# A change to a kernel

A Trainium2 kernel in raw Bass. Each change is traced through the code before it is run; then its result is given, and at the end why.

## The inputs

From the reference program:

~~~python
kernel_name = 'mk_lm_tower_d1_tok_ids256_r4_2d59cb'
~~~

The reference program's inputs, by name, type and shape:

~~~text
x: int32 [8, 1024]
L0_tok_turns: float32 [50257, 4]
L0_tok_poly_coeffs: float32 [4, 5, 64]
L0_attn_Wq: float32 [64, 512]
L0_attn_bq: float32 [512]
L0_attn_Wk: float32 [64, 512]
L0_attn_bk: float32 [512]
L0_attn_Wv: float32 [64, 512]
L0_attn_bv: float32 [512]
L0_attn_Wo: float32 [512, 64]
L0_attn_bo: float32 [64]
L0_ffn_ln1_w: float32 [64]
L0_ffn_ln2_w: float32 [64]
L0_ffn_wq: float32 [64, 64]
L0_ffn_wk: float32 [32, 64]
L0_ffn_wv: float32 [32, 64]
L0_ffn_wo: float32 [64, 64]
L0_ffn_router_w: float32 [8, 64]
L0_ffn_w1: float32 [8, 170, 64]
L0_ffn_w2: float32 [8, 64, 170]
L0_ffn_w3: float32 [8, 170, 64]
~~~

## The kernel

This version passes the check below. Parts that the changes do not touch are left out, as marked.

~~~python
import math
from contextlib import ExitStack
import concourse.bass as bass
from concourse import mybir
ALU = mybir.AluOpType
ACT = mybir.ActivationFunctionType
AX = mybir.AxisListType.X
F32 = mybir.dt.float32
BF16 = mybir.dt.bfloat16
I32 = mybir.dt.int32
P = 128
B, S, D = 8, 1024, 64
NT = B * S // P
TB = S // P
VOCAB, TURNS, DEGS = 50257, 4, 5
H = 8
NHEADS = B * H
PHI = (1.0 + math.sqrt(5.0)) / 2.0
C1 = PHI * math.sqrt(2.0) * 51.85
C2 = math.pi / PHI
ROUND = 1.5 * 2.0 ** 23
QSCALE = 1618.0 / (8.0 * 3.0)
EXPSCALE = 3.0 / (1618.0 * PHI * PHI)
TURN = C1 / (2.0 * math.pi)
EPS = 1e-5
def wait(eng, s, v):
    if not isinstance(v, int) or v > 0:
        eng.wait_ge(s, v)
def held(eng, s, v):
    if not isinstance(v, int) or v > 0:
        eng.wait_ge(s, v)
        eng.nop(nofuse=True)
def embed(nc, ident, hres, xT_dram, wvo, ids, turns, coeffs, Wv, bv, Wo, bo):
    with ExitStack() as ctx:
        def sb(name, shape, dt=F32):
            return ctx.enter_context(nc.sbuf_tensor(name, shape, dt))
        def sem(name):
            return ctx.enter_context(nc.semaphore(name))
# ... lines 39 to 63 left out
        ps_a = ctx.enter_context(nc.psum_tensor("ps_a", [P, 2, 512], F32))
        ps_e = ctx.enter_context(nc.psum_tensor("ps_e", [P, 2, 512], F32))
        ps_x = ctx.enter_context(nc.psum_tensor("ps_x", [P, 2, 1024], F32))
# ... lines 67 to 77 left out
        def _(sp):
            sp.dma_start(ids_i[:], ids.rearrange("b (t p) -> (b t) p", p=P)).then_inc(ids_in, 16)
            sp.dma_start(wv1[0:D, :], Wv).then_inc(w_in, 16)
            sp.dma_start(wv1[D:D + 1, :], bv.rearrange("(a n) -> a n", a=1)).then_inc(w_in, 16)
            sp.dma_start(wo_h[:], Wo.rearrange("(h d) o -> d h o", d=D)).then_inc(w_in, 16)
            sp.dma_start(bo_all[:], bo.partition_broadcast(P)).then_inc(w_in, 16)
            sp.wait_ge(zeroed, 2)
            for j in range(4):
                sp.dma_start(coef4[32 * j:32 * j + TURNS * DEGS, j * D:(j + 1) * D],
                             coeffs.rearrange("t d o -> (t d) o")).then_inc(coef_in, 16)
            for b in range(B):
                sp.wait_ge(nT_sb, b + 1)
                sp.dma_start(xT_dram[:, b * S:(b + 1) * S], xT[:, b % 2, :]).then_inc(nT_out[b % 2], 16)
            for n in nT_out:
                sp.wait_ge(n, 16 * B // 2)
        @block.gpsimd
        def _(pool):
            nc.gpsimd.memset(coef4[:], 0.0).then_inc(zeroed, 1)
            nc.gpsimd.memset(pw[:], 0.0).then_inc(zeroed, 1)
            pool.wait_ge(idx_ok, 1)
            for t in range(NT):
                nc.gpsimd.indirect_dma_start(
                    out=base[:, t, :], out_offset=None, in_=turns[:, :],
                    in_offset=bass.IndirectOffsetOnAxis(ap=idx[:, t:t + 1], axis=0)).then_inc(got, 16)
        @block.scalar
        def _(act):
            act.wait_ge(got, 16 * NT)
            nc.scalar.activation(mag[:], base[:], ACT.Abs).then_inc(magn, 1)
            nc.scalar.activation(sgn[:], base[:], ACT.Sign).then_inc(magn, 1)
            for g in range(NT // 4):
                act.wait_ge(pT, g + 1)
                if g >= 2:
                    act.wait_ge(emb, g - 1)
                nc.scalar.activation(pwT[:, g % 2, :], ps_a[:, g % 2, 0:P], ACT.Copy).then_inc(pT_sb, 1)
            act.wait_ge(wT, 1)
            nc.scalar.activation(wvT[:, 0:4, :], ps_x[0:D, 0, 0:4 * (D + 1)].rearrange("p (h c) -> p h c", h=4),
                                 ACT.Copy).then_inc(wT_sb, 1)
            nc.scalar.activation(wvT[:, 4:8, :], ps_x[0:D, 1, 0:4 * (D + 1)].rearrange("p (h c) -> p h c", h=4),
                                 ACT.Copy).then_inc(wT_sb, 1)
            act.wait_ge(wm, 1)
            nc.scalar.activation(wvo[:], ps_a[0:D + 1, 0, :], ACT.Copy).then_inc(wm_sb, 1)
            act.wait_ge(ln, 3)
            nc.scalar.activation(sq[:], cen[:], ACT.Square).then_inc(sqd, 1)
            act.wait_ge(ln, 5)
            nc.scalar.activation(std[:], var[:], ACT.Sqrt).then_inc(rooted, 1)
            for b in range(B):
                act.wait_ge(nT, b + 1)
                if b >= 2:
                    act.wait_ge(nT_out[b % 2], 16 * (b // 2))
                nc.scalar.activation(xT[:, b % 2, :], ps_x[0:D, b % 2, :], ACT.Copy).then_inc(nT_sb, 1)
        @block.vector
        def _(dve):
            dve.wait_ge(ids_in, 16)
            nc.vector.tensor_copy(ids_f[:], ids_i[:]).then_inc(idf, 1)
            dve.wait_ge(idT, 1)
            nc.vector.tensor_copy(idx[:], ps_a[:, 0, 0:NT]).then_inc(idx_ok, 1)
            dve.wait_ge(magn, 2)
            nc.vector.tensor_scalar(rnd[:], mag[:], ROUND, -ROUND, ALU.add, ALU.add).then_inc(trunc, 1)
            dve.wait_ge(trunc, 1)
            nc.vector.tensor_tensor(over[:], rnd[:], mag[:], ALU.is_gt).then_inc(trunc, 1)
            dve.wait_ge(trunc, 2)
            nc.vector.tensor_tensor(rnd[:], rnd[:], over[:], ALU.subtract).then_inc(trunc, 1)
            dve.wait_ge(trunc, 3)
            dve.wait_ge(zeroed, 2)
            pv = pw[:, :, 0:TURNS * DEGS].rearrange("p n (t d) -> p n t d", d=DEGS)
            nc.vector.memset(pv[:, :, :, 0], 1.0).then_inc(pows, 1)
            nc.vector.tensor_tensor(pv[:, :, :, 1], rnd[:], sgn[:], ALU.mult).then_inc(pows, 1)
            dve.wait_ge(pows, 2)
            for d in range(2, DEGS):
                nc.vector.tensor_tensor(pv[:, :, :, d], pv[:, :, :, d - 1], pv[:, :, :, 1], ALU.mult).then_inc(pows, 1)
                dve.wait_ge(pows, d + 1)
            for e in range(NT // 8):
                dve.wait_ge(emb, 2 * e + 2)
                nc.vector.tensor_copy(hres[:, 8 * e:8 * e + 8, :],
                                      ps_e[:, e % 2, :].rearrange("p (t d) -> p t d", d=D)).then_inc(emb_sb, 1)
            dve.wait_ge(emb_sb, NT // 8)
            nc.vector.tensor_reduce(s1[:], hres[:], AX, ALU.add).then_inc(ln, 1)
            dve.wait_ge(ln, 1)
            nc.vector.tensor_scalar(mean[:], s1[:], 1.0 / D, None, ALU.mult).then_inc(ln, 1)
            dve.wait_ge(ln, 2)
            nc.vector.tensor_tensor(cen[:], hres[:], mean[:].unsqueeze(2).to_broadcast([P, NT, D]),
                                    ALU.subtract).then_inc(ln, 1)
            dve.wait_ge(w_in, 64)
            nc.vector.tensor_tensor(hres[:], hres[:], bo_all[:].unsqueeze(1).to_broadcast([P, NT, D]),
                                    ALU.add)
            dve.wait_ge(sqd, 1)
            nc.vector.tensor_reduce(s2[:], sq[:], AX, ALU.add).then_inc(ln, 1)
            dve.wait_ge(ln, 4)
            nc.vector.tensor_scalar(var[:], s2[:], 1.0 / D, EPS, ALU.mult, ALU.add).then_inc(ln, 1)
            dve.wait_ge(rooted, 1)
            nc.vector.reciprocal(rstd[:], std[:]).then_inc(ln, 1)
            dve.wait_ge(ln, 6)
            for b in range(B):
                if b >= 2:
                    dve.wait_ge(nT, b - 1)
                nc.vector.tensor_tensor(xn[:, b % 2], cen[:, TB * b:TB * b + TB, :],
                                        rstd[:, TB * b:TB * b + TB].unsqueeze(2).to_broadcast([P, TB, D]),
                                        ALU.mult).then_inc(normed, 1)
        @block.tensor
        def _(pe):
            pe.wait_ge(idf, 1)
            nc.tensor.transpose(ps_a[:, 0, 0:NT], ids_f[:], ident[0:NT, 0:NT]).then_inc(idT, 1)
            pe.wait_ge(w_in, 64)
            for h in range(H):
                mm = nc.tensor.transpose(ps_x[0:D, h // 4, (h % 4) * (D + 1):(h % 4 + 1) * (D + 1)],
                                         wv1[:, h * D:(h + 1) * D], ident[0:D + 1, 0:D + 1])
            mm.then_inc(wT, 1)
            pe.wait_ge(coef_in, 64)
            pe.wait_ge(pows, DEGS)
            pe.wait_ge(idx_ok, 1)
            for g in range(NT // 4):
                if g >= 2:
                    pe.wait_ge(pT_sb, g - 1)
                nc.tensor.transpose(ps_a[:, g % 2, 0:P], pw[:, 4 * g:4 * g + 4, :].rearrange("p t c -> p (t c)"),
                                    ident[:]).then_inc(pT, 1)
                pe.wait_ge(pT_sb, g + 1)
                if g >= 4:
                    pe.wait_ge(emb_sb, g // 2 - 1)
                o = (g % 2) * 4 * D
                nc.tensor.matmul(ps_e[:, (g // 2) % 2, o:o + 4 * D], pwT[:, g % 2, :], coef4[:],
                                 start=True, stop=True).then_inc(emb, 1)
            pe.wait_ge(wT_sb, 2)
            for h in range(H):
                mm = nc.tensor.matmul(ps_a[0:D + 1, 0, h * D:(h + 1) * D], wvT[:, h, :], wo_h[:, h, :],
                                      start=True, stop=True)
            mm.then_inc(wm, 1)
            for b in range(B):
                pe.wait_ge(normed, b + 1)
                if b >= 2:
                    pe.wait_ge(nT_sb, b - 1)
                for t in range(TB):
                    mm = nc.tensor.transpose(ps_x[0:D, b % 2, t * P:(t + 1) * P], xn[:, b % 2, t, :], ident[:])
                mm.then_inc(nT, 1)
def lattice(nc, ident, hres, xT_dram, wvo, Wq, bq, Wk, bk):
    RING = 8
    with ExitStack() as ctx:
        def sb(name, shape, dt=F32):
            return ctx.enter_context(nc.sbuf_tensor(name, shape, dt))
        def sem(name):
            return ctx.enter_context(nc.semaphore(name))
# ... lines 218 to 221 left out
        kT = sb("kT", [P, 2, S])
        vo = sb("vo", [P, TB, D])
        mag = sb("mag2", [P, 4, 512])
        wgt = sb("wgt", [P, 4, 512])
        att = sb("att", [P, 2, TB, S])
        nturn = sb("nturn", [P, TB, S], BF16)
        ag = sb("ag", [P, 2 * TB, 512])
        work = sb("work", [P, RING, 512])
        sinb = sb("sinb", [P, RING, 512])
        mx = sb("mx", [P, 2, 2 * TB])
        nb = sb("nb", [P, 2, TB])
        ssum = sb("ssum", [P, TB])
        rs = sb("rs", [P, TB])
        negI = sb("negI", [P, P], BF16)
        halfpi = sb("halfpi", [P, 1])
        banks = ctx.enter_context(nc.psum_tensor("banks", [P, 7, 512], F32))
        outp = ctx.enter_context(nc.psum_tensor("outp", [P, 512], F32))
        names = ("consts loadq loadv projd qk_sb vald v_sb qk mags rounded kept factor filtered bias expd "
                 "recip weights weights2 turned xpose squared gauss agd cosd acd nned sined tmul summed av outd").split()
        (consts, loadq, loadv, projd, qk_sb, vald, v_sb, qk, mags, rounded, kept, factor, filtered, bias,
         expd, recip, weights, weights2, turned, xpose, squared, gauss, agd, cosd, acd, nned, sined, tmul, summed,
         av, outd) = (sem("l_" + n) for n in names)
        NTILE = 2 * TB
        NX = 2 * NTILE
        STEPS = 44
        SCORE = [5, 7, 9, 11] + list(range(12, 24))
        ABS, RND, KEEP, FACT, FILT = (1, 1, 2, 2, 3)
        PROJ, VAL = 18, 25 + STEPS
        EXP = STEPS + 3
        GAUSS = STEPS + 12
        SINE = STEPS + 28
        AV = [SINE + 6 + 8 * k // 5 for k in range(NTILE)]
        OUT = AV[-1] + 1
        EV = 2
        PACE = 2
        TURNS = EXP + 3
        DVE_ROWS = (TB // 2 - 1, TB - 1)
        block = ctx.enter_context(nc.Block())
        def over_heads(eng, iteration):
            iteration(0, 0)
            iteration(1, 1)
            with eng.Fori(1, NHEADS // 2 - 1) as i:
                iteration(2 * i, 0)
                iteration(2 * i + 1, 1)
            for t in range(NHEADS - 2, NHEADS + 2):
                iteration(t, t % 2)
        def stages(t, par, s):
            for stage in (2, 1, 0):
                g = t - stage
                if not isinstance(g, int) or 0 <= g < NHEADS:
                    yield g, (par - stage) % 2, s + STEPS * stage
        def score_bank(n):
            return banks[:, n % 4]
        def gauss_bank(d):
            return banks[:, 4 + d % 3]
        def sine_bank(k):
            return banks[:, 3 + k % 4]
        @block.sync
        def _(sp):
            def tokens(t):
                return xT_dram[:, bass.ds((t // H) * S, S)]
            def load_q(t):
                wait(sp, projd, 2 * t)
                h = t % H
                sp.dma_start(xq[0:D, :], tokens(t)).then_inc(loadq, 16)
                sp.dma_start(wqk[0:D, 0:D], Wq[:, bass.ds(h * D, D)]).then_inc(loadq, 16)
                sp.dma_start(wqk[0:D, D:P], Wk[:, bass.ds(h * D, D)]).then_inc(loadq, 16)
                sp.dma_start(wqk[D:D + 1, 0:D], bq.rearrange("(a n) -> a n", a=1)[:, bass.ds(h * D, D)]).then_inc(loadq, 16)
                sp.dma_start(wqk[D:D + 1, D:P], bk.rearrange("(a n) -> a n", a=1)[:, bass.ds(h * D, D)]).then_inc(loadq, 16)
            def load_v(t):
                wait(sp, vald, t)
                sp.dma_start(xv[0:D, :], tokens(t)).then_inc(loadv, 16)
            load_q(0)
            load_q(1)
            load_v(0)
            with sp.Fori(2, NHEADS) as t:
                load_q(t)
                load_v(t - 1)
            load_v(NHEADS - 1)
        @block.gpsimd
        def _(pool):
            nc.gpsimd.memset(xq[D:D + 1, :], 1.0).then_inc(consts, 1)
            pool.wait_ge(consts, 1)
            nc.gpsimd.memset(xv[D:D + 1, :], 1.0).then_inc(consts, 1)
            pool.wait_ge(consts, 2)
            nc.gpsimd.memset(negI[:], 0.0).then_inc(consts, 1)
            pool.wait_ge(consts, 3)
            nc.gpsimd.affine_select(out=negI[:], in_=negI[:], compare_op=ALU.not_equal, fill=-1.0,
                                    base=0, pattern=[[-1, P]], channel_multiplier=1).then_inc(consts, 1)
            nc.gpsimd.memset(halfpi[:], math.pi / 2).then_inc(consts, 1)
            pool.wait_ge(consts, 5)
            nc.gpsimd.memset(qT[D:P], 0.0).then_inc(consts, 1)
            pool.wait_ge(consts, 6)
            nc.gpsimd.memset(kT[D:P], 0.0).then_inc(consts, 1)
            def iteration(t, par):
                for s in range(STEPS):
                    for g, p, a in stages(t, par, s):
                        k = a - SINE - 5
                        if 0 <= k < NTILE:
                            wait(pool, tmul, NTILE * g + k + 1)
                            nc.gpsimd.tensor_tensor(sinb[:, k % RING], sinb[:, k % RING], work[:, k % RING],
                                                    ALU.add).then_inc(summed, 1)
                        j = a - EXP - 1
                        if 0 <= j < TB and j not in DVE_ROWS:
                            held(pool, recip, TB * g + j + 1)
                            nc.gpsimd.tensor_scalar(att[:, p, j], att[:, p, j], rs[:, j:j + 1], TURN,
                                                    ALU.mult, ALU.mult).then_inc(weights, 1)
            over_heads(pool, iteration)
        @block.scalar
        def _(act):
            act.wait_ge(consts, 7)
            def projections(g, p, c):
                wait(act, projd, 2 * g + c + 1)
                if c == 0:
                    wait(act, qk, NTILE * (g - 1))
                cols = slice(c * 512, (c + 1) * 512)
                nc.scalar.activation(qT[0:D, p, cols], outp[0:D], ACT.Copy, scale=QSCALE).then_inc(qk_sb, 1)
                nc.scalar.activation(kT[0:D, p, cols], outp[D:P], ACT.Copy).then_inc(qk_sb, 1)
            projections(0, 0, 0)
            projections(0, 0, 1)
            def iteration(t, par):
                for s in range(STEPS):
                    for c in range(2):
                        if s == PROJ + EV + 2 * c and (not isinstance(t, int) or t + 1 < NHEADS):
                            projections(t + 1, 1 - par, c)
                    for g, p, a in stages(t, par, s):
                        if a == VAL + EV:
                            wait(act, vald, g + 1)
                            wait(act, av, NTILE * g)
                            nc.scalar.activation(vo[:], outp[:].rearrange("p (t d) -> p t d", d=D),
                                                 ACT.Copy, scale=1.0 / TURN).then_inc(v_sb, 1)
                        j = a - EXP
                        if 0 <= j < TB:
                            wait(act, bias, TB * g + j + 1)
                            nc.scalar.activation(att[:, p, j], att[:, p, j], ACT.Exp,
                                                 bias=nb[:, p, j:j + 1], scale=EXPSCALE,
                                                 accum_out=ssum[:, j:j + 1]).then_inc(expd, 1)
                        k = a - SINE - 1
                        if 0 <= k < NTILE:
                            wait(act, xpose, NX * g + NTILE + k + 1)
                            if k < RING:
                                wait(act, agd, NTILE * (g + 1) - RING + k + 1)
                            else:
                                wait(act, summed, NTILE * g + k - RING + 1)
                            nc.scalar.activation(work[:, k % RING], sine_bank(k), ACT.Sin,
                                                 bias=halfpi[:, 0:1], scale=-C2 / TURN).then_inc(cosd, 1)
                        k = a - SINE - 3
                        if 0 <= k < NTILE:
                            wait(act, nned, NTILE * g + k + 1)
                            wait(act, av, NTILE * g + k - RING + 1)
                            nc.scalar.activation(sinb[:, k % RING], sine_bank(k), ACT.Sin,
                                                 scale=2.0 * math.pi * (1.0 - 2.0 ** -22)).then_inc(sined, 1)
                    for g, p, a in stages(t, par, s):
                        d = a - GAUSS - 1
                        if 0 <= d < NTILE:
                            wait(act, xpose, NX * g + d + 1)
                            if d < RING:
                                wait(act, summed, NTILE * g - RING + d + 1)
                            else:
                                wait(act, agd, NTILE * g + d - RING + 1)
                            nc.scalar.activation(work[:, d % RING], gauss_bank(d), ACT.Square,
                                                 scale=1.0 / TURN).then_inc(squared, 1)
                    for g, p, a in stages(t, par, s):
                        if a - ABS in SCORE:
                            n = SCORE.index(a - ABS)
                            wait(act, qk, NTILE * g + n + 1)
                            wait(act, kept, NTILE * g + n - 3)
                            nc.scalar.activation(mag[:, n % 4], score_bank(n), ACT.Abs).then_inc(mags, 1)
                    for g, p, a in stages(t, par, s):
                        d = a - GAUSS - 1
                        if 0 <= d < NTILE:
                            wait(act, squared, NTILE * g + d + 1)
                            nc.scalar.activation(work[:, d % RING], work[:, d % RING], ACT.Exp,
                                                 scale=-1.0 / PHI).then_inc(gauss, 1)
            over_heads(act, iteration)
        @block.vector
        def _(dve):
            def iteration(t, par):
                for s in range(STEPS):
                    for g, p, a in stages(t, par, s):
                        k = a - SINE - 2
                        if 0 <= k < NTILE:
                            wait(dve, cosd, NTILE * g + k + 1)
                            nc.vector.tensor_tensor(work[:, k % RING], sine_bank(k), work[:, k % RING],
                                                    ALU.mult).then_inc(acd, 1)
# ... lines 407 to 411 left out
                        if a == OUT:
                            wait(dve, av, NTILE * (g + 1))
                            hv = hres[:, bass.ds((g // H) * TB, TB), :]
                            nc.vector.tensor_tensor(hv, outp[:].rearrange("p (t d) -> p t d", d=D), hv,
                                                    ALU.add).then_inc(outd, 1)
                        j = a - EXP - 1
                        if 0 <= j < TB:
                            wait(dve, expd, TB * g + j + 1)
                            nc.vector.reciprocal(rs[:, j:j + 1], ssum[:, j:j + 1]).then_inc(recip, 1)
                        if a - RND in SCORE:
                            n = SCORE.index(a - RND)
                            wait(dve, mags, NTILE * g + n + 1)
                            wait(dve, filtered, NTILE * g + n - 3)
                            nc.vector.tensor_scalar(wgt[:, n % 4], mag[:, n % 4], 1.0 / 6.0, ROUND,
                                                    ALU.add, ALU.add).then_inc(rounded, 1)
                        if a - KEEP in SCORE:
                            n = SCORE.index(a - KEEP)
                            wait(dve, rounded, NTILE * g + n + 1)
                            nc.vector.scalar_tensor_tensor(wgt[:, n % 4], wgt[:, n % 4], ROUND, mag[:, n % 4],
                                                           ALU.subtract, ALU.is_gt).then_inc(kept, 1)
                    for g, p, a in stages(t, par, s):
                        if a - FACT in SCORE:
                            n = SCORE.index(a - FACT)
                            wait(dve, kept, NTILE * g + n + 1)
                            nc.vector.tensor_scalar(wgt[:, n % 4], wgt[:, n % 4], PHI, None,
                                                    ALU.add).then_inc(factor, 1)
                        d = a - GAUSS - 2
                        if 0 <= d < NTILE:
                            wait(dve, gauss, NTILE * g + d + 1)
                            nc.vector.tensor_tensor(ag[:, d], gauss_bank(d), work[:, d % RING],
                                                    ALU.mult).then_inc(agd, 1)
                        j = a - EXP - 1
                        if j in DVE_ROWS:
                            wait(dve, recip, TB * g + j + 1)
                            nc.vector.tensor_scalar(att[:, p, j], att[:, p, j], rs[:, j:j + 1], TURN,
                                                    ALU.mult, ALU.mult).then_inc(weights2, 1)
                        j = a - TURNS
                        if 0 <= j < TB:
                            if j in DVE_ROWS:
                                wait(dve, weights2, 2 * g + j // 4 + 1)
                            else:
                                wait(dve, weights, (TB - 2) * g + j + 1 - j // 4)
                            wait(dve, nned, NTILE * g)
                            nc.vector.tensor_scalar(nturn[:, j], att[:, p, j], ROUND, -ROUND,
                                                    ALU.add, ALU.add).then_inc(turned, 1)
                    for g, p, a in stages(t, par, s):
                        if a - FILT in SCORE:
                            n = SCORE.index(a - FILT)
                            u, c = n // 2, n % 2
                            wait(dve, factor, NTILE * g + n + 1)
                            wait(dve, filtered, NTILE * g + n)
                            wait(dve, xpose, NX * (g - 1))
                            dve.nop(nofuse=True)
                            nc.vector.tensor_tensor_reduce(
                                att[:, p, u, c * 512:(c + 1) * 512], wgt[:, n % 4], score_bank(n), 1.0,
                                mx[:, p, n - 1:n] if c else -3.0e38, ALU.mult, ALU.max,
                                mx[:, p, n:n + 1]).then_inc(filtered, 1)
                        if a - FILT - 1 in SCORE and SCORE.index(a - FILT - 1) % 2 == 1:
                            n = SCORE.index(a - FILT - 1)
                            u = n // 2
                            wait(dve, filtered, NTILE * g + n + 1)
                            nc.vector.tensor_scalar(nb[:, p, u:u + 1], mx[:, p, n:n + 1], -EXPSCALE, None,
                                                    ALU.mult).then_inc(bias, 1)
            over_heads(dve, iteration)
        @block.tensor
        def _(pe):
            pe.wait_ge(consts, 7)
            def project(g, c):
                wait(pe, loadq, 80 * (g + 1))
                if c == 0:
                    wait(pe, outd, g - 2)
                else:
                    wait(pe, qk_sb, 4 * g + 2)
                nc.tensor.matmul(outp[:], wqk[:], xq[:, c * 512:(c + 1) * 512], start=True, stop=True).then_inc(projd, 1)
            project(0, 0)
            project(0, 1)
            def fill(g, p, bank, kt, half):
                wait(pe, weights, (TB - 2) * g + (TB // 2 - 1) * (half + 1))
                wait(pe, weights2, 2 * g + half + 1)
                for i in range(4):
                    mm = nc.tensor.matmul(bank[:, i * P:(i + 1) * P],
                                          att[:, p, 4 * half + i, kt * P:(kt + 1) * P], ident[:],
                                          is_transpose=True, start=(i == 0), stop=(i == 3), skip_group_check=True)
                mm.then_inc(xpose, 1)
            def iteration(t, par):
                for s in range(STEPS):
                    for g, p, a in stages(t, par, s):
                        k = a - SINE - 3
                        if 0 <= k < NTILE:
# ... lines 501 to 507 left out
                            mm.then_inc(nned, 1)
                        if a in SCORE:
                            n = SCORE.index(a)
                            if n < 2:
                                wait(pe, qk_sb, 4 * (g + 1))
# ... lines 513 to 538 left out
                        if a in AV:
                            k = AV.index(a)
                            wait(pe, summed, NTILE * g + k + 1)
                            if k == 0:
# ... lines 543 to 563 left out
NH, NKV, HD = 4, 2, 16
NE, HID = 8, 170
NC = -(-NE * HID // P)
PAIRS = [(e, j) for e in range(NE) for j in range(HID * e // P, (HID * (e + 1) - 1) // P + 1)]
LAG = 2
EPS_RMS = 1e-6
def causal(nc, ident, hres, x2, wqk4, wvT, woT, ln1, cosT, sinT):
    with ExitStack() as ctx:
        def sb(name, shape, dt=F32):
            return ctx.enter_context(nc.sbuf_tensor(name, shape, dt))
        UNITS = [(qt, h) for qt in range(TB) for h in range(NH)]
        NU = len(UNITS)
# ... lines 576 to 585 left out
        one = sb("c_one", [P, P], BF16)
# ... lines 587 to 602 left out
        sc = ctx.enter_context(nc.psum_tensor("c_sc", [P, 2, S], F32))
        pt = ctx.enter_context(nc.psum_tensor("c_pt", [P, 3, 512], F32))
        yp = ctx.enter_context(nc.psum_tensor("c_yp", [P, 512], F32))
        names = ("w_in consts wmul ln sqd rooted scaled xT xT_sb proj cosd sind roped pt_done pt_sb sc_done vd v_sb "
                 "maxed expd yd summed spread recip ynorm wo_add").split()
        (w_in, consts, wmul, ln, sqd, rooted, scaled, xT, xT_sb, proj, cosd, sind, roped, pt_done, pt_sb, sc_done,
         vd, v_sb, maxed, expd, yd, summed, spread, recip, ynorm, wo_add) = (ctx.enter_context(nc.semaphore("c_" + n)) for n in names)
        TURN_AT, APPLY_AT = 2, 3
        NORM_AT = APPLY_AT
        YT_AT, WO_AT = APPLY_AT + 2, APPLY_AT + 4
        PIECES = {9: "x", 13: "p0", 15: "p1", 17: "p2", 19: "p3", 21: "v"}
        SEQUENCE = [x for n in range(NU) for x in [n] + ([PIECES[n]] if n in PIECES else [])]
        SLOT = {kind: i % 2 for i, kind in enumerate(PIECES.values())}
        assert all(SEQUENCE.index(kind) % 2 == s for kind, s in SLOT.items()) and len(SEQUENCE) % 2 == 0
        def score_slot(n):
            return SEQUENCE.index(n) % 2
        def parts(n):
            return UNITS[n][0] // 4 + 1
        def uses(first, last):
            o = []
            for n in range(NU if not last else APPLY_AT + 5):
                m = n - TURN_AT
                if (m >= 0 and not last) or (m < 0 and not first):
                    o += [("g", m, g) for g in range(parts(m % NU))]
                if n == YT_AT and not first:
                    o += [("y", 0), ("y", 1)]
                if n == WO_AT and not first:
                    o += [("w",)]
            return o
        RING = uses(False, False)
        FIRST, LAST = uses(True, False), uses(False, True)
        NR = len(RING)
        SHORT = NR - len(FIRST)
        assert NR % 3 == 0
        def use(b, what):
            if isinstance(b, int):
                return FIRST.index(what) + 1 if b == 0 else NR * b - SHORT + (LAST if b == B else RING).index(what) + 1
            return NR * b - SHORT + RING.index(what) + 1
        def bank(b, what):
            k = use(b, what) if isinstance(b, int) else RING.index(what) + 1 - SHORT
            return pt[:, k % 3]
        def turned(b, n, g=None):
            g = parts(n) - 1 if g is None else g
            over = n + TURN_AT >= NU
            return (b + 1, ("g", n - NU, g)) if over else (b, ("g", n, g))
        def at(b, n, lag):
            return (b, n - lag) if n >= lag else (b - 1, n - lag + NU)
        def steps(b):
            return APPLY_AT + 5 if isinstance(b, int) and b == B else NU
        def pieces(b):
            return not isinstance(b, int) or b + 1 < B
        def exists(b):
            return not isinstance(b, int) or 0 <= b < B
        def over_batches(eng, body):
            body(0, 0)
            with eng.Fori(1, B // 2) as i:
                body(2 * i - 1, 1)
                body(2 * i, 0)
            body(B - 1, (B - 1) % 2)
            body(B, B % 2)
        block = ctx.enter_context(nc.Block())
        @block.sync
        def _(sp):
            for dst, src in ((wqk[:], wqk4), (wv[:], wvT), (wo[:], woT), (cs[:], cosT), (sn[:], sinT),
                             (lnw[:], ln1.rearrange("(p a) -> p a", a=1))):
                sp.dma_start(dst, src).then_inc(w_in, 16)
            sp.wait_ge(w_in, 96)
        @block.gpsimd
        def _(pool):
            for tile, fill, n in ((mask, -1e30, 0), (one, 1.0, 2)):
                nc.gpsimd.memset(tile[:], 0.0).then_inc(consts, 1)
                pool.wait_ge(consts, n + 1)
                nc.gpsimd.affine_select(out=tile[:], in_=tile[:],
                                        compare_op=ALU.is_ge if tile is mask else ALU.not_equal, fill=fill,
                                        base=0, pattern=[[-1, P]], channel_multiplier=1).then_inc(consts, 1)
            nc.gpsimd.memset(own[:], 1.0).then_inc(consts, 1)
            for n, (base, sign) in enumerate(((0, 1), (31, -1))):
                pool.wait_ge(consts, 5 + n)
                nc.gpsimd.affine_select(out=own[:], in_=own[:], compare_op=ALU.is_ge, fill=0.0, base=base,
                                        pattern=[[-32 * sign, NH]], channel_multiplier=sign).then_inc(consts, 1)
            pool.wait_ge(consts, 7)
            def rope(b, par):
                held(pool, sind, 2 * b + 1)
                nc.gpsimd.tensor_tensor(q_r[:], q_r[:], q_s[:], ALU.add).then_inc(summed, 1)
                held(pool, summed, b + 1)
                for h in range(NH):
                    nc.gpsimd.tensor_scalar(q_h[:, par, h], q_r[:], own[:, h:h + 1], 1.0,
                                            ALU.mult, ALU.mult).then_inc(spread, 1)
                held(pool, sind, 2 * b + 2)
                nc.gpsimd.tensor_tensor(k_r[:, par], k_r[:, par], k_s[:], ALU.add).then_inc(roped, 1)
            rope(0, 0)
            def body(b, par):
                if exists(b - 1):
                    held(pool, pt_sb, use(b, ("w",)))
                    xv = x2[:, bass.ds((b - 1) * TB, TB), :]
                    hv = hres[:, bass.ds((b - 1) * TB, TB), :]
                    nc.gpsimd.tensor_tensor(hv, hv, xv, ALU.add).then_inc(wo_add, 1)
                if pieces(b):
                    rope(b + 1, 1 - par)
            over_batches(pool, body)
        @block.scalar
        def _(act):
            act.wait_ge(ln, 3)
            nc.scalar.activation(sq[:], x2[:], ACT.Square).then_inc(sqd, 1)
            act.wait_ge(ln, 5)
            nc.scalar.activation(std[:], var[:], ACT.Sqrt).then_inc(rooted, 1)
            act.wait_ge(ln, 7)
            nc.scalar.activation(sq[:], x2[:], ACT.Square).then_inc(sqd, 1)
            act.wait_ge(ln, 9)
            nc.scalar.activation(rms[:], ms[:], ACT.Sqrt).then_inc(rooted, 1)
            def tokens_out(b):
                wait(act, xT, b + 1)
                wait(act, proj, 4 * b)
                wait(act, vd, b)
                nc.scalar.activation(xsT[:], sc[0:D, SLOT["x"]], ACT.Copy).then_inc(xT_sb, 1)
            def values_out(b, par):
                wait(act, vd, b + 1)
                nc.scalar.activation(v[:, par], sc[:, SLOT["v"], 0:TB * NKV * HD], ACT.Copy).then_inc(v_sb, 1)
            tokens_out(0)
            values_out(0, 0)
            def body(b, par):
                for n in range(steps(b)):
                    if exists(b):
                        wait(act, maxed, NU * b + n + 1)
                        if n >= 4 or exists(b - 1):
                            wait(act, pt_done, use(*turned(*at(b, n, 4))))
                        w = (UNITS[n][0] + 1) * P
                        nc.scalar.activation(pr[:, n % 4, 0:w], sc[:, score_slot(n), 0:w], ACT.Exp,
                                             bias=nm[:, par, n:n + 1], scale=1.0,
                                             accum_out=sm[:, par, n:n + 1]).then_inc(expd, 1)
                    if pieces(b) and PIECES.get(n) == "x":
                        tokens_out(b + 1)
                    if pieces(b) and PIECES.get(n) == "v":
                        values_out(b + 1, 1 - par)
            over_batches(act, body)
        @block.vector
        def _(dve):
            dve.wait_ge(w_in, 96)
            nc.vector.tensor_scalar(wqk[:, 0:2], wqk[:, 0:2], lnw[:, 0:1], 1.0 / math.sqrt(HD),
                                    ALU.mult, ALU.mult).then_inc(wmul, 1)
            nc.vector.tensor_scalar(wqk[:, 2:4], wqk[:, 2:4], lnw[:, 0:1], None, ALU.mult).then_inc(wmul, 1)
            nc.vector.tensor_scalar(wv[:], wv[:], lnw[:, 0:1], None, ALU.mult).then_inc(wmul, 1)
            nc.vector.tensor_reduce(s1[:], hres[:], AX, ALU.add).then_inc(ln, 1)
            dve.wait_ge(ln, 1)
            nc.vector.tensor_scalar(mean[:], s1[:], 1.0 / D, None, ALU.mult).then_inc(ln, 1)
            dve.wait_ge(ln, 2)
            nc.vector.tensor_tensor(x2[:], hres[:], mean[:].unsqueeze(2).to_broadcast([P, NT, D]),
                                    ALU.subtract).then_inc(ln, 1)
            dve.wait_ge(sqd, 1)
            nc.vector.tensor_reduce(s2[:], sq[:], AX, ALU.add).then_inc(ln, 1)
            dve.wait_ge(ln, 4)
            nc.vector.tensor_scalar(var[:], s2[:], 1.0 / D, EPS, ALU.mult, ALU.add).then_inc(ln, 1)
            dve.wait_ge(rooted, 1)
            nc.vector.reciprocal(rstd[:], std[:]).then_inc(ln, 1)
# ... lines 757 to 759 left out
            dve.wait_ge(sqd, 2)
            nc.vector.tensor_reduce(s2[:], sq[:], AX, ALU.add).then_inc(ln, 1)
            dve.wait_ge(ln, 8)
            nc.vector.tensor_scalar(ms[:], s2[:], 1.0 / D, EPS_RMS, ALU.mult, ALU.add).then_inc(ln, 1)
            dve.wait_ge(rooted, 2)
            nc.vector.reciprocal(rinv[:], rms[:]).then_inc(ln, 1)
            dve.wait_ge(ln, 10)
            def scale_tokens(b):
                wait(dve, xT, b)
                nc.vector.tensor_tensor(xs[:], x2[:, bass.ds(b * TB, TB), :],
                                        rinv[:, bass.ds(b * TB, TB)].unsqueeze(2).to_broadcast([P, TB, D]),
                                        ALU.mult).then_inc(scaled, 1)
            def table(b, par, i):
                dst, tab, done = ((q_r[:], cs, cosd), (q_s[:], sn, sind), (k_r[:, par], cs, cosd),
                                  (k_s[:], sn, sind))[i]
                wait(dve, proj, 4 * b + i + 1)
                wait(dve, roped, b)
                nc.vector.tensor_tensor(dst, sc[:, SLOT["p%d" % i]], tab[:], ALU.mult).then_inc(done, 1)
# ... lines 778 to 780 left out
            def body(b, par):
                for n in range(steps(b)):
# ... lines 783 to 813 left out
                    if n == WO_AT and exists(b - 1):
                        wait(dve, pt_done, use(b, ("w",)))
                        xv = x2[:, bass.ds((b - 1) * TB, TB), :]
                        nc.vector.tensor_tensor(xv, bank(b, ("w",)).rearrange("p (t d) -> p t d", d=D), xv,
                                                ALU.add).then_inc(pt_sb, 1)
            over_batches(dve, body)
        @block.tensor
        def _(pe):
            pe.wait_ge(wmul, 3)
            pe.wait_ge(consts, 7)
            def freed(b, item):
                if isinstance(item, int):
                    wait(pe, expd, NU * b + item + 1)
                else:
                    s, count = {"x": (xT_sb, b + 1), "p0": (cosd, 2 * b + 1), "p1": (sind, 2 * b + 1),
                                "p2": (cosd, 2 * b + 2), "p3": (sind, 2 * b + 2), "v": (v_sb, b + 1)}[item]
                    wait(pe, s, count)
# ... lines 831 to 850 left out
            PREPARE = list(PIECES.values())
# ... lines 852 to 924 left out
def experts(nc, ident, hres, x3, router, w1T, w3T, w2T, ln2, out):
    with ExitStack() as ctx:
        def sb(name, shape, dt=F32):
            return ctx.enter_context(nc.sbuf_tensor(name, shape, dt))
# ... lines 929 to 952 left out
        hp = ctx.enter_context(nc.psum_tensor("e_hp", [P, 3, 2, 512], F32))
        op = ctx.enter_context(nc.psum_tensor("e_op", [P, 2, 512], F32))
        names = ("w_in ranked wmul rm sqd rooted scaled xTd xT_sb logit routed lexp hpd silud hhd opd woutd added "
                 "out_dma wsplit xsplit").split()
        (w_in, ranked, wmul, rm, sqd, rooted, scaled, xTd, xT_sb, logit, routed, lexp, hpd, silud, hhd, opd, woutd,
         added, out_dma, wsplit, xsplit) = (ctx.enter_context(nc.semaphore("e_" + n)) for n in names)
        NU = 2 * NC
        NR = 22
        DOWN = [2 * ((HID * (e + 1) - 1) // P) + 1 + LAG for e in range(NE)]
        WEIGH = [n + 1 for n in DOWN]
        PIECES = {4: "x", 8: "l"}
        SEQUENCE = [x for n in range(NU) for x in [n] + ([PIECES[n]] if n in PIECES else [])]
        SLOT = {x: i % 3 for i, x in enumerate(SEQUENCE)}
        assert len(SEQUENCE) % 3 == 0
        def at(b, n, table):
            for e, m in enumerate(table):
                if m % NU == n:
                    yield (b - m // NU, e)
        def exists(b):
            return not isinstance(b, int) or 0 <= b < B
        def steps(b):
            return max(WEIGH) % NU + 1 if isinstance(b, int) and b == B else NU
        def pieces(b):
            return not isinstance(b, int) or b + 1 < B
        def over_batches(eng, body):
            body(0, 0)
            with eng.Fori(1, B // 2) as i:
                body(2 * i - 1, 1)
                body(2 * i, 0)
            body(B - 1, (B - 1) % 2)
            body(B, B % 2)
# ... lines 984 to 986 left out
        def _(sp):
            for dst, src in ((rt[:], router), (w1[0:D], w1T), (w1[D:P], w1T), (w3[0:D], w3T), (w3[D:P], w3T), (w2[:], w2T),
                             (lnw[0:D], ln2.rearrange("(p a) -> p a", a=1)), (lnw[D:P], ln2.rearrange("(p a) -> p a", a=1))):
                sp.dma_start(dst, src).then_inc(w_in, 16)
            sp.wait_ge(w_in, 128)
            def store(b):
                wait(sp, added, NE * (b + 1))
                sp.dma_start(out_v[bass.ds(b, 1)].rearrange("a p t d -> (a p) t d"),
                             hres[:, bass.ds(b * TB, TB), :]).then_inc(out_dma, 16)
            store(0)
            with sp.Fori(1, B) as b:
                store(b)
            sp.wait_ge(out_dma, 16 * B)
        @block.gpsimd
        def _(pool):
            nc.gpsimd.iota(rank_i[:], pattern=[[0, TB], [-1, NE]], base=NE, channel_multiplier=0).then_inc(ranked, 1)
            def add(b):
                for e in range(NE):
                    held(pool, woutd, NE * b + e + 1)
                    held(pool, added, NE * b + e)
                    hv = hres[:, bass.ds(b * TB, TB), :]
                    nc.gpsimd.tensor_tensor(hv, hv, wout[:, e % 2], ALU.add).then_inc(added, 1)
            add(0)
            with pool.Fori(1, B) as b:
                add(b)
        @block.scalar
        def _(act):
            nc.scalar.activation(sq[:], x3[:], ACT.Square).then_inc(sqd, 1)
            act.wait_ge(rm, 2)
            nc.scalar.activation(rms[:], ms[:], ACT.Sqrt).then_inc(rooted, 1)
            def tokens_out(b, par):
                wait(act, xTd, b + 1)
                wait(act, logit, b)
                wait(act, xsplit, 5 * b)
                nc.scalar.activation(xT[:], hp[:, SLOT["x"]].rearrange("p a n -> p (a n)"),
                                     ACT.Copy).then_inc(xT_sb, 1)
            def exponentials(b):
                wait(act, routed, NR * b + 2)
                nc.scalar.activation(prob[:], prob[:], ACT.Exp).then_inc(lexp, 1)
            tokens_out(0, 0)
            exponentials(0)
            def body(b, par):
                for n in range(steps(b)):
                    if exists(b):
                        wait(act, hpd, NU * b + n + 1)
                        wait(act, hhd, NU * b + n - 1)
                        nc.scalar.activation(sl[:, n % 2], hp[:, SLOT[n], 0], ACT.Silu).then_inc(silud, 1)
                    if pieces(b) and PIECES.get(n) == "x":
                        tokens_out(b + 1, 1 - par)
                    if pieces(b) and PIECES.get(n - 2) == "l":
                        exponentials(b + 1)
            over_batches(act, body)
        @block.vector
        def _(dve):
            dve.wait_ge(w_in, 128)
            nc.vector.tensor_scalar(rt[:], rt[:], lnw[0:D, 0:1], None, ALU.mult).then_inc(wmul, 1)
            for t in (w1, w3):
                nc.vector.tensor_scalar(t[:], t[:], lnw[:, 0:1], None, ALU.mult).then_inc(wmul, 1)
            dve.wait_ge(wmul, 3)
            up, low = slice(0, D), slice(D, P)
# ... lines 1047 to 1059 left out
            dve.wait_ge(sqd, 1)
            nc.vector.tensor_reduce(s2[:], sq[:], AX, ALU.add).then_inc(rm, 1)
            dve.wait_ge(rm, 1)
            nc.vector.tensor_scalar(ms[:], s2[:], 1.0 / D, EPS_RMS, ALU.mult, ALU.add).then_inc(rm, 1)
            dve.wait_ge(rooted, 1)
            nc.vector.reciprocal(rinv[:], rms[:]).then_inc(rm, 1)
            dve.wait_ge(rm, 3)
            dve.wait_ge(wmul, 4)
            def scale_tokens(b):
                wait(dve, xTd, b)
                for twice in range(2):
                    nc.vector.tensor_tensor(xs[:, :, twice], x3[:, bass.ds(b * TB, TB), :],
                                            rinv[:, bass.ds(b * TB, TB)].unsqueeze(2).to_broadcast([P, TB, D]),
                                            ALU.mult).then_inc(scaled, 1)
            def split_tokens(b, par):
                def part(n, ins):
                    ins.then_inc(xsplit, 1)
                    wait(dve, xsplit, 5 * b + n)
                wait(dve, xT_sb, b + 1)
                part(1, nc.vector.tensor_copy(xparts[:, 0], xT[:]))
                part(2, nc.vector.tensor_tensor(xrest[:], xT[:], xparts[:, 0], ALU.subtract))
                part(3, nc.vector.tensor_copy(xparts[:, 1], xrest[:]))
                nc.vector.tensor_copy(xp[up, par, 0], xparts[up, 0])
                nc.vector.tensor_copy(xp[low, par, 0], xparts[low, 1])
                nc.vector.tensor_copy(xp[low, par, 1], xparts[low, 0]).then_inc(xsplit, 1)
                part(5, nc.vector.tensor_tensor(xp[up, par, 1], xrest[up], xparts[up, 1], ALU.subtract))
            V = nc.vector
            def wide(x):
                return x[:].unsqueeze(2).to_broadcast([P, TB, NE])
            def did(b, step, ins):
                ins.then_inc(routed, 1)
                wait(dve, routed, NR * b + step)
            def logits_in(b):
                lg = hp[:, SLOT["l"], 0, 0:TB * NE].rearrange("p (t e) -> p t e", e=NE)
                wait(dve, logit, b + 1)
                did(b, 1, V.tensor_reduce(c1[:], lg, AX, ALU.max))
                did(b, 2, V.tensor_tensor(prob[:], lg, wide(c1), ALU.subtract))
            def normalize(b):
                wait(dve, lexp, b + 1)
                did(b, 3, V.tensor_reduce(c2[:], prob[:], AX, ALU.add))
                did(b, 4, V.reciprocal(c3[:], c2[:]))
                did(b, 5, V.tensor_tensor(prob[:], prob[:], wide(c3), ALU.mult))
            def choose(b, first, m, hot, c):
                did(b, first, V.tensor_reduce(m[:], prob[:], AX, ALU.max))
                did(b, first + 1, V.tensor_tensor(tmp[:], prob[:], wide(m), ALU.is_equal))
                did(b, first + 2, V.tensor_tensor(tmp[:], tmp[:], rank[:], ALU.mult))
                did(b, first + 3, V.tensor_reduce(c[:], tmp[:], AX, ALU.max))
                did(b, first + 4, V.tensor_tensor(hot[:], tmp[:], wide(c), ALU.is_equal))
            def choose_first(b):
                choose(b, 6, m1, hot1, c1)
                did(b, 11, V.scalar_tensor_tensor(out=prob[:], in0=hot1[:], scalar=-4.0, in1=prob[:],
                                                  op0=ALU.mult, op1=ALU.add))
            def choose_second(b):
                choose(b, 12, m2, hot2, c2)
            def weights_of(b, par):
                did(b, 17, V.scalar_tensor_tensor(out=c3[:], in0=m1[:], scalar=1e-9, in1=m2[:], op0=ALU.add,
                                                  op1=ALU.add))
                did(b, 18, V.reciprocal(c1[:], c3[:]))
                V.tensor_tensor(m1[:], m1[:], c1[:], ALU.mult)
                did(b, 19, V.tensor_tensor(m2[:], m2[:], c1[:], ALU.mult))
                did(b, 20, V.tensor_tensor(hot1[:], hot1[:], wide(m1), ALU.mult))
                did(b, 21, V.tensor_tensor(hot2[:], hot2[:], wide(m2), ALU.mult))
                did(b, 22, V.tensor_tensor(wts[:, par], hot1[:], hot2[:], ALU.add))
# ... lines 1123 to 1164 left out
            def freed(b, item):
                if item == "x":
                    wait(pe, xT_sb, b + 1)
                elif item == "l":
                    wait(pe, routed, NR * b + 2)
                else:
                    wait(pe, hhd, NU * b + item + 1)
# ... lines 1172 to 1226 left out
def tower(nc, a, out):
    with ExitStack() as ctx:
        ident = ctx.enter_context(nc.sbuf_tensor("ident", [P, P], F32))
        hres = ctx.enter_context(nc.sbuf_tensor("hres", [P, NT, D], F32))
        wvo = ctx.enter_context(nc.sbuf_tensor("wvo", [D + 1, H * D], F32))
        xT_dram = nc.dram_tensor("xT_dram", (D, B * S), F32, kind="Internal").ap()
        made = ctx.enter_context(nc.semaphore("made"))
        with nc.Block() as block:
            @block.gpsimd
            def _(pool):
                nc.gpsimd.memset(ident[:], 0.0).then_inc(made, 1)
                pool.wait_ge(made, 1)
                nc.gpsimd.affine_select(out=ident[:], in_=ident[:], compare_op=ALU.not_equal, fill=1.0,
                                        base=0, pattern=[[-1, P]], channel_multiplier=1).then_inc(made, 1)
                pool.wait_ge(made, 2)
        embed(nc, ident, hres, xT_dram, wvo, a["x"], a["L0_tok_turns"], a["L0_tok_poly_coeffs"],
              a["L0_attn_Wv"], a["L0_attn_bv"], a["L0_attn_Wo"], a["L0_attn_bo"])
        lattice(nc, ident, hres, xT_dram, wvo, a["L0_attn_Wq"], a["L0_attn_bq"], a["L0_attn_Wk"],
                a["L0_attn_bk"])
        x2 = ctx.enter_context(nc.sbuf_tensor("x2", [P, NT, D], F32))
        causal(nc, ident, hres, x2, a["wqk4"], a["wvT"], a["woT"], a["L0_ffn_ln1_w"], a["cosT"], a["sinT"])
        experts(nc, ident, hres, x2, a["routerT"], a["w1T"], a["w3T"], a["w2T"], a["L0_ffn_ln2_w"], out)
_INS = ["x", "L0_tok_turns", "L0_tok_poly_coeffs", "L0_attn_Wq", "L0_attn_bq", "L0_attn_Wk", "L0_attn_bk",
# ... lines 1250 to 1252 left out
    def spread(w, heads, swap):
        o = _np.zeros((D, P), w.dtype)
        for h in range(NH):
            r = w[heads[h] * HD:(heads[h] + 1) * HD]
            if swap:
                r = _np.concatenate([r[HD // 2:], r[:HD // 2]])
            o[:, 32 * h:32 * h + HD] = r.T
        return o
# ... lines 1261 to 1268 left out
    def hid(n):
        w = _np.asarray(inputs["L0_ffn_" + n])
        o = _np.zeros((D, NC * P), w.dtype)
        o[:, :NE * HID] = w.transpose(2, 0, 1).reshape(D, NE * HID)
        return o
# ... lines 1274 to 1286 left out
def kernel(**inputs):
# ... lines 1288 to 1294 left out
    for name, a in given.items():
        a = _np.ascontiguousarray(a)
        arrays[f"in_{name}"] = a
        aps[name] = nc.dram_tensor(f"in_{name}", a.shape, _mybir.dt.from_np(a.dtype), kind="ExternalInput").ap()
    out = nc.dram_tensor("out", (B, S, D), _mybir.dt.float32, kind="ExternalOutput").ap()
# ... lines 1300 to 1303 left out
~~~

## The check

Each version is built for the chip and then run in the instruction-level simulator with its race detector on. The run must end, and the outputs must be finite and agree with the reference within bounds. A version can fail by a data race, a semaphore race, a deadlock, NaN or inf, wrong values, a read of memory that it has not written, or a refusal by the build. The simulator fills memory that was never written with NaN and refuses most reads of bytes that still belong to an earlier tile. The race detector takes semaphore waits and drains, with what follows from them, as order. Queue order serves between TensorE's matmuls and transposes, except in the row-tile case below; on another engine it does not order a compute instruction's write after an earlier compute instruction's read, whatever the distance. It also counts as data races, when nothing orders them, two engines on one PSUM bank and 32-partition quadrant, reads included; two matmuls from different row tiles of one tiling mode into one bank and quadrant; and two Pool instructions in which different Q7 cores both read or both write the same 16 partitions, the cores being counted from each operand's start partition. A wait on an engine's compute instruction covers its earlier compute instructions. Most reads of SBUF or PSUM bytes last written under another tensor's name are refused, padding included.

## Change 1, to the kernel above

~~~diff
--- before.py
+++ after.py
@@ -234,6 +234,7 @@
         rs = sb("rs", [P, TB])
         negI = sb("negI", [P, P], BF16)
         halfpi = sb("halfpi", [P, 1])
+        phi1 = sb("phi1", [P, 1])
         banks = ctx.enter_context(nc.psum_tensor("banks", [P, 7, 512], F32))
         outp = ctx.enter_context(nc.psum_tensor("outp", [P, 512], F32))
         names = ("consts loadq loadv projd qk_sb vald v_sb qk mags rounded kept factor filtered bias expd "
@@ -310,6 +311,7 @@
                                     base=0, pattern=[[-1, P]], channel_multiplier=1).then_inc(consts, 1)
             nc.gpsimd.memset(halfpi[:], math.pi / 2).then_inc(consts, 1)
             pool.wait_ge(consts, 5)
+            nc.gpsimd.memset(phi1[:], PHI)
             nc.gpsimd.memset(qT[D:P], 0.0).then_inc(consts, 1)
             pool.wait_ge(consts, 6)
             nc.gpsimd.memset(kT[D:P], 0.0).then_inc(consts, 1)
@@ -388,6 +390,12 @@
                             wait(act, kept, NTILE * g + n - 3)
                             nc.scalar.activation(mag[:, n % 4], score_bank(n), ACT.Abs).then_inc(mags, 1)
                     for g, p, a in stages(t, par, s):
+                        if a - FACT in SCORE:
+                            n = SCORE.index(a - FACT)
+                            wait(act, kept, NTILE * g + n + 1)
+                            nc.scalar.activation(wgt[:, n % 4], wgt[:, n % 4], ACT.Identity,
+                                                 bias=phi1[:, 0:1], scale=1.0).then_inc(factor, 1)
+                    for g, p, a in stages(t, par, s):
                         d = a - GAUSS - 1
                         if 0 <= d < NTILE:
                             wait(act, squared, NTILE * g + d + 1)
@@ -430,11 +438,6 @@
                             nc.vector.scalar_tensor_tensor(wgt[:, n % 4], wgt[:, n % 4], ROUND, mag[:, n % 4],
                                                            ALU.subtract, ALU.is_gt).then_inc(kept, 1)
                     for g, p, a in stages(t, par, s):
-                        if a - FACT in SCORE:
-                            n = SCORE.index(a - FACT)
-                            wait(dve, kept, NTILE * g + n + 1)
-                            nc.vector.tensor_scalar(wgt[:, n % 4], wgt[:, n % 4], PHI, None,
-                                                    ALU.add).then_inc(factor, 1)
                         d = a - GAUSS - 2
                         if 0 <= d < NTILE:
                             wait(dve, gauss, NTILE * g + d + 1)
~~~

### Trace

1. The diff, hunk by hunk.
- Hunk 1 allocates `phi1 = sb("phi1", [P, 1])`, fp32, in SBUF.
- Hunk 2 adds `nc.gpsimd.memset(phi1[:], PHI)` on Pool with no increment, between `pool.wait_ge(consts, 5)` and the `qT[D:P]` memset.
- Hunk 3 adds a ScalarE Identity in place on `wgt[:, n % 4]`, bias `phi1[:, 0:1]`. It waits `kept` and increments `factor`.
- Hunk 4 removes the VectorE add of PHI, together with `wait(dve, kept, NTILE * g + n + 1)` and its `factor` increment.

2. Space and operands. `phi1` is 4 bytes a partition, so no sum is formed. The new activation reads and writes fp32 SBUF with a `[128,1]` fp32 pointer bias. The Trainium skill, "ScalarE: Activation LUTs", lists such a bias as legal and identity as present in every table set. The value is fma(x, 1.0, PHI) on x in {0, 1}, the same sum as before.

3. Is `phi1` written before ScalarE reads it? The memset carries no increment. The next Pool instructions take `consts` to 6 (`qT`) and 7 (`kT`). ScalarE opens with `act.wait_ge(consts, 7)`, and the check states that a wait on an engine's compute instruction covers its earlier compute instructions. The counts stay 1 to 7.

4. Do the two adjacent Pool memsets clash? No wait stands between `memset(phi1[:], PHI)` and `memset(qT[D:P], 0.0)`. The check counts as a race two Pool instructions in which different Q7 cores both write the same 16 partitions, with cores counted from each operand's start partition.
- `phi1[:]` starts at partition 0. Core k writes 16k..16k+15, so cores 4 to 7 write 64..127.
- `qT[D:P]` starts at partition 64. Cores 0 to 3 write 64..127.
- Partitions 64..79 are written by core 4 in the first instruction and by core 0 in the second.

The rule as stated speaks of partitions, not bytes, so different tensors do not exempt the pair. In the passing code `pool.wait_ge(consts, 5)` separated the `halfpi` memset (start 0) from the `qT` memset (start 64), two unrelated tensors with exactly this geometry. The new memset sits after that wait. The Trainium skill, "GPSIMD Engine Reference", warns that consecutive Pool instructions are no barrier between cores. Nothing orders this pair: a data race in the lattice prologue. The following `pool.wait_ge(consts, 6)` covers `phi1` against the `kT` memset only.

5. The `wgt` chain, with NTILE = 16 and RND, KEEP, FACT, FILT = 1, 2, 2, 3. For g = 0, n = 0, SCORE[0] = 5:
- a = 6: VectorE rounds into slot 0, `rounded` = 1.
- a = 7: VectorE keeps, `kept` = 1. ScalarE waits `kept` >= 1 and writes slot 0, `factor` = 1.
- a = 8: the filter waits `factor` >= 1 and reads slot 0.

For n = 4 (SCORE 12, slot 0) the rounding write waits `filtered` >= 1, which follows `factor` 1, so the ScalarE access precedes the overwrite. For g = 63, n = 15 (slot 3), the waits are `kept` >= 1024 and `factor` >= 1024, and each head gives 16 increments, 64 × 16 = 1024. `factor` has one incrementing engine, now ScalarE.

6. The removed wait. `wait(dve, kept, ...)` ordered VectorE after its own keep. The filter of n waits `factor` n+1, which ScalarE raises only after `kept` n+1, so the order survives through ScalarE. The rewrite of `mag` by Abs has its own `wait(act, kept, NTILE * g + n - 3)`.

7. Deadlock? At step s ScalarE now needs the keep of the same step on VectorE. That keep lies in the first VectorE loop. Before it, VectorE waits on:
- `cosd` at a − SINE − 2, produced one step earlier;
- `expd` at a − EXP − 1, one step earlier;
- `mags` at a − RND. ABS = RND = 1, so this is the same step, but the Abs loop precedes the new loop on ScalarE.

The Gauss Exp now stands behind the new wait, and VectorE needs `gauss` only at a − GAUSS − 2, the next step. The filter at step s needs `factor` from step s − 1. Lines 407 to 411 of the VectorE loop and parts of the TensorE iteration are left out. Among the printed lines no cycle forms.

8. Weighing. Steps 2, 3, 5, 6 and 7 close on quoted waits. Step 4 does not: the pair is unordered on every schedule and comes at the start of `lattice`, before any score tile. The doubt is whether the detector applies the Pool rule across different tensors; its wording by partition says it does. The forecast is a data race between the `phi1` and `qT[D:P]` memsets.

Verdict before the run: it fails with a data race (chance of passing: 10 in 100).

### Result

The version failed with a data race.

~~~text
RaceCondition: Serialization hazard (Pool instruction with Q7 core 4 writing SBUF partitions 64-79 then Pool instruction with Q7 core 0 writing SBUF partitions 64-79): the earlier instruction is Pool instruction #79 and engine Pool is only synchronized with Pool instructions through #78 when the current instruction issues; two Q7 cores both reading, or both writing, the same 16 SBUF partitions at the same time can corrupt data and hang the Pool engine (seen on trn2 hardware). Make the Pool engine wait for the earlier instruction's completion before it issues the current one.
Earlier instruction:
I-708 :  PL Memset wait:S[l_consts]>=5 out=[dt.float32@phi1_set:[[1, 128], [1, 1]]] mode=Const constant=1070537661 
Current instruction:
I-709 :  PL Memset out=[dt.float32@qT_set+131072:[[2048, 64], [1, 2048]]] mode=Const constant=0  update:S[l_consts]++1
~~~

## Trying a fix

Step 4 found this fault: the earlier instruction, I-708, is the `phi1` memset behind `l_consts` >= 5, where core 4 writes partitions 64-79. I-709 is the unguarded `qT[D:P]` memset, where core 0 writes them. A wait must separate them; starting `phi1` before the `halfpi` memset reuses the existing one.

~~~diff
--- before.py
+++ after.py
@@ -310,7 +310,7 @@
             nc.gpsimd.affine_select(out=negI[:], in_=negI[:], compare_op=ALU.not_equal, fill=-1.0,
                                     base=0, pattern=[[-1, P]], channel_multiplier=1).then_inc(consts, 1)
+            nc.gpsimd.memset(phi1[:], PHI)
             nc.gpsimd.memset(halfpi[:], math.pi / 2).then_inc(consts, 1)
             pool.wait_ge(consts, 5)
-            nc.gpsimd.memset(phi1[:], PHI)
             nc.gpsimd.memset(qT[D:P], 0.0).then_inc(consts, 1)
             pool.wait_ge(consts, 6)
~~~

The affine_select on `negI`, `phi1` and `halfpi` all start at partition 0, so each core keeps its own partitions. The wait for `consts` >= 5 covers `halfpi` and the earlier `phi1` memset before `qT[D:P]` starts, and no count changes. ScalarE's wait for 7 still covers `phi1`. The remaining risk is a second fault in the moved addition, such as a cycle through left-out lines; the printed `kept` and `factor` waits close, so a pass is likely. Chance of passing: 93 in 100.

The patched version passed the check.

The run confirms that the moved `phi1` memset passes, with the addition of PHI still on ScalarE; the patched version was not run on a chip. The patch cures the fault: the existing wait for `consts` >= 5 now stands between `phi1` and `qT[D:P]`, and no wait or count is added. It gives up no part of the change.

## Why change 1 failed

The deciding rule is the check's: two Pool instructions in which different Q7 cores write the same 16 partitions need a wait or an explicit drain between them, with cores counted from each operand's start partition. Before the change, `pool.wait_ge(consts, 5)` kept `halfpi` and `qT` apart.

On a chip, the message says that such a pair can corrupt data and hang Pool, as seen on trn2 hardware.

The trace in hindsight. Step 4 decided it. Step 7's list of what VectorE waits on before the keep is incomplete: it omits the printed waits on `av` at `a == OUT`, on `filtered` and on `rounded`. The result settles the doubt in step 8: the Pool rule applies across different tensors. Step 7 rested partly on left-out VectorE and TensorE lines. The patched version keeps the same ScalarE loop and passed, so in the simulator no deadlock forms there, and the `wgt` chain of steps 5 and 6 holds. Step 4 cited the GPSIMD warning, which covers reads of another core's writes; the write-write rule came from the check's text. The trace named no second fault, and the run showed none.

To carry over. When a Pool instruction is inserted into a chain of Pool instructions, compare the start partitions of its operands with those of every Pool instruction before or after it that no wait or drain separates from it. Where different Q7 cores would both read or both write the same 16 partitions, a wait or drain must stand between the pair, even for unrelated tensors.
